# A change to a kernel

A Trainium2 kernel in raw Bass. Each change is traced through the code before it is run; then its result is given, and at the end why.

## The inputs

The reference program's inputs, by name, type and shape:

~~~text
x: float32 [64, 64, 256]
ctx_2048: float32 [64, 64, 256]
mask_Bx1xSxS2_ff0: float32 [64, 1, 64, 64]
mask_BxS2_ik0: int32 [64, 64]
L0_xattn_Wn: float32 [64, 64]
L0_xattn_bn: float32 [64]
L0_xattn_Wm: float32 [64, 64]
L0_xattn_bm: float32 [64]
L0_xattn_Wl: float32 [64, 64]
L0_xattn_bl: float32 [64]
L0_xattn_Wo: float32 [64, 64]
L0_xattn_bo: float32 [64]
L1_xattn_Wq: float32 [256, 256]
L1_xattn_bq: float32 [256]
L1_xattn_Wk: float32 [256, 64]
L1_xattn_bk: float32 [64]
L1_xattn_Wv: float32 [256, 64]
L1_xattn_bv: float32 [64]
L1_xattn_Wo: float32 [256, 256]
L1_xattn_bo: float32 [256]
L1_xattn_gamma: float32 [256]
L1_xattn_beta: float32 [256]
L2_xattn_q_w: float32 [256, 256]
L2_xattn_q_b: float32 [256]
L2_xattn_kv_w: float32 [256, 512]
L2_xattn_kv_b: float32 [512]
L2_xattn_out_w: float32 [256, 256]
L2_xattn_out_b: float32 [256]
L2_xattn_postnorm_w: float32 [256]
L2_xattn_mlp_w1: float32 [256, 1024]
L2_xattn_mlp_b1: float32 [1024]
L2_xattn_mlp_w2: float32 [1024, 256]
L2_xattn_mlp_b2: float32 [256]
L3_xattn_ln1_w: float32 [256]
L3_xattn_ln1_b: float32 [256]
L3_xattn_ln2_w: float32 [256]
L3_xattn_ln2_b: float32 [256]
L3_xattn_maa_x: float32 [256]
L3_xattn_maa_w1: float32 [256, 160]
L3_xattn_maa_w2: float32 [5, 32, 256]
L3_xattn_maa_stack: float32 [1, 5, 256]
L3_xattn_time_decay: float32 [256]
L3_xattn_td_w1: float32 [256, 64]
L3_xattn_td_w2: float32 [64, 256]
L3_xattn_u: float32 [32, 8, 1]
L3_xattn_Wr: float32 [256, 256]
L3_xattn_Wk: float32 [256, 256]
L3_xattn_Wv: float32 [256, 256]
L3_xattn_Wg: float32 [256, 256]
L3_xattn_Wo: float32 [256, 256]
L3_xattn_gn_w: float32 [256]
L3_xattn_gn_b: float32 [256]
L3_xattn_ffn_maa_k: float32 [256]
L3_xattn_ffn_maa_r: float32 [256]
L3_xattn_Wfk: float32 [256, 256]
L3_xattn_Wfr: float32 [256, 256]
L3_xattn_Wfv: float32 [256, 256]
~~~

## The kernel

This version passes the check below. Parts that the changes do not touch are left out, as marked.

~~~python
from contextlib import ExitStack
import concourse.bass as bass
from concourse import mybir
from concourse.alu_op_type import AluOpType as ALU
F32 = mybir.dt.float32
I32 = mybir.dt.int32
ACT = mybir.ActivationFunctionType
X = mybir.AxisListType.X
B, L, E = 64, 64, 256
NB = 8
NP = NB // 2
GROUPS = B // NB
TOK = NB * L
KT = E // 128
KVH, GQ, HD1 = 8, 4, 8
HD2, KEYS = 16, 2 * L
HPT = 128 // HD2
HID = 4 * E
HS = 8
NMIX, DM, DD = 5, 32, 64
LP = L + 1
SOFT = 6
MASKED = -1.0e30
def _vector_rows():
    rows, at = {}, 0
    for name, n in (("bn", 1), ("bm", 1), ("bl", 1), ("bo", 1), ("bq", GQ), ("bk", 1), ("bv", 1),
                    ("gamma", 2), ("beta", 2), ("q_b", 2), ("k_b", 2), ("v_b", 2), ("post", 2), ("b1", HID // 128),
                    ("ln1_w", 2), ("ln1_b", 2), ("ln2_w", 2), ("ln2_b", 2), ("maa_x", 2), ("maa", 2 * NMIX),
                    ("decay", 2), ("u", 2), ("gn_w", 2), ("gn_b", 2), ("ffn_k", 2), ("ffn_r", 2)):
        rows[name] = (at, n)
        at += n
    return rows, at
def build(nc, a, out):
    with ExitStack() as ctx:
        def sb(name, shape, dt=F32):
            return ctx.enter_context(nc.sbuf_tensor(name, shape, dt))
        sems = {}
        def sig(name):
            if name not in sems:
                sems[name] = ctx.enter_context(nc.semaphore(name))
            return sems[name]
        banks = [ctx.enter_context(nc.psum_tensor(f"bank{i}", [128, 512], F32)) for i in range(8)]
        RINGS = {"score": [0, 1], "turn": [2, 3, 4, 5], "late": [6, 7]}
# ... lines 44 to 48 left out
        def fill(pe, ring, tile):
            b = RINGS[ring][turns.get(ring, 0) % len(RINGS[ring])]
            turns[ring] = turns.get(ring, 0) + 1
            n = fills.get(b, 0)
            if n:
                pe.wait_ge(sig(f"bank{b}_free"), n)
            fills[b] = n + 1
            place[tile] = (b, n + 1)
            return banks[b], sig(f"bank{b}_full")
# ... lines 58 to 63 left out
            def link(ins):
                count[0] += 1
                ins.then_inc(sig(name), 1)
                eng.wait_ge(sig(name), count[0])
# ... lines 68 to 71 left out
        pick = sb("pick", [128, HS, 128])
# ... lines 73 to 76 left out
        ones2 = sb("ones2", [128, 48])
# ... lines 78 to 82 left out
        def v(name, n=0):
            return vec[:, ROWS[name][0] + n:ROWS[name][0] + n + 1]
# ... lines 85 to 87 left out
        wv1 = sb("wv1", [128, KT, KVH * HD1])
        wo1 = sb("wo1", [128, 2, E])
        wq2 = sb("wq2", [128, KT, E])
        wkv2 = sb("wkv2", [128, KT, 2 * E])
        wo2 = sb("wo2", [128, KT, E])
# ... lines 93 to 103 stand in the diff
        row_gamma = sb("row_gamma", [128, E])
        x0 = sb("x0", [128, NP, E])
        c0 = sb("c0", [128, NP, E])
        mask1 = sb("mask1", [128, NB, L])
        mask2 = sb("mask2", [128, NB, KEYS])
        s0 = sb("s0", [128, KT, NB, HS])
        hT = sb("hT", [128, KT, NB, 2, L])
# ... lines 111 to 117 left out
        qring = sb("qring", [128, 2, KT, HPT // 2, L])
        seg_max = sb("seg_max", [128, SOFT, 8])
        vbd = sb("vbd", [128, NB, 4, 48])
# ... lines 121 to 123 left out
        late = sb("late", [128, 10856])
# ... lines 125 to 134 left out
        def cut(t, at, *shape):
            n = 1
            for size in shape:
                n *= size
            flat = t[:, at:at + n]
            if len(shape) == 1:
                return flat
            names = "abcde"[:len(shape)]
            return flat.rearrange(f"p ({' '.join(names)}) -> p {' '.join(names)}",
                                  **{k: size for k, size in zip(names, shape)})
# ... lines 145 to 154 left out
        pT1 = cut(early, 0, 2, 4, 2, GQ, L)
        pT2 = cut(early, 0, 4, 2, KT, 2, 128)
        attended = cut(early, 6144, 2, 2, 2 * L)
        over = cut(early, 6656, 2, 256)
        kT1 = cut(early, 0, NP, L)
        kbd = cut(early, 4096, NP, KVH, L)
        x1T = cut(early, 8192, 2, KT, 2, 2, L)
        q1 = cut(early, 9216, NP, GQ, L)
        k2T = cut(early, 4096, KT, NB, KEYS)
        q2T = cut(early, 7168, KT, NB, L)
# ... lines 165 to 167 left out
        gT = cut(early, 0, HID // 128, TOK)
        xnT = cut(early, 7168, 2, KT, TOK // 2)
        PT = NB * LP
        xh3 = cut(late, 3120, NP, E)
        xaP = cut(late, 5168, KT, NB, LP)
        sx = cut(late, 6208, KT, TOK)
        kP = cut(late, 0, KT, NB, LP)
        vP = cut(late, 1040, KT, NB, LP)
        wP = cut(late, 2080, KT, NB, LP)
        rT = cut(late, 3120, KT, TOK)
        gg = cut(late, 4144, KT, TOK)
        xm = cut(late, 7232, 2, KT, TOK)
        xf = cut(late, 9280, 2, TOK)
# ... lines 181 to 183 left out
        rs = cut(late, 8808, 2, 512)
        ruk = cut(late, 9832, KT, TOK)
        sq = cut(late, 6192, KT, TOK)
        rgn = cut(late, 7216, KT, TOK)
        ogT = cut(late, 8240, KT, TOK)
# ... lines 189 to 197 stand in the diff
            return a[name].rearrange("b c t -> (b c) t").rearrange("(n p q) t -> n q p t", p=NP, q=128)
        x_in, c_in = nat("x"), nat("ctx_2048")
        out_v = out.rearrange("b c t -> (b c) t").rearrange("(n p q) t -> n q p t", p=NP, q=128)
        mask1_in = a["mask_Bx1xSxS2_ff0"].rearrange("(n b) o l s -> n (o l) b s", b=NB)
        mask2_in = a["mask_BxS2_ik0"].rearrange("(n b) s -> n b s", b=NB)
# ... lines 203 to 205 left out
        def load_ahead(act, after, wait_for_context, wait_for_input):
            wait_for_context()
            act.dma_start(c0[:, :, :], c_in[after]).then_inc(sig("c0_in"), 16)
            for rows in (slice(0, 64), slice(64, 128)):
                act.dma_start(mask1[rows, :, :], mask1_in[after]).then_inc(sig("mask1_in"), 16)
# ... lines 211 to 216 left out
        def normalize_ahead(dve, link):
# ... lines 218 to 229 left out
            for n in range(2 * NP):
                dst, src = (ch, c0) if n < NP else (xh0, x0)
                nc.vector.tensor_scalar(dst[:, n % NP, :], src[:, n % NP, :], mv[:, n, 0:1], rstd[:, n:n + 1],
                                        ALU.subtract, ALU.mult).then_inc(sig("ahead_ready"), 1)
        new_block()
        with nc.Block() as block:
            @block.gpsimd
            def _(pool):
                link = linker(pool, "pool_step")
# ... lines 239 to 245 stand in the diff
                nc.gpsimd.memset(ones32[:, 0:16], 1.0)
                nc.gpsimd.memset(ones32[:, 16:32], 0.0)
                nc.gpsimd.memset(ones32[:, 32:48], 1.0)
                link(nc.gpsimd.memset(mask2[:, :, :], 0.0))
                pool.sem_inc(sig("zeroed"), 1)
                def band(t, shape, step, width):
# ... lines 252 to 254 left out
                    link(nc.gpsimd.affine_select(out=t, in_=t, compare_op=ALU.is_ge, fill=0.0, base=0,
                                                 pattern=pattern, channel_multiplier=1))
                    link(nc.gpsimd.affine_select(out=t, in_=t, compare_op=ALU.is_ge, fill=0.0, base=width - 1,
# ... lines 258 to 264 left out
                srcs = [("gamma", "L1_xattn_gamma"), ("beta", "L1_xattn_beta"), ("q_b", "L2_xattn_q_b"),
                        ("post", "L2_xattn_postnorm_w"), ("b1", "L2_xattn_mlp_b1"), ("ln1_w", L3 + "ln1_w"),
                        ("ln1_b", L3 + "ln1_b"), ("ln2_w", L3 + "ln2_w"), ("ln2_b", L3 + "ln2_b"),
                        ("maa_x", L3 + "maa_x"), ("decay", L3 + "time_decay"), ("gn_w", L3 + "gn_w"),
                        ("gn_b", L3 + "gn_b"), ("ffn_k", L3 + "ffn_maa_k"), ("ffn_r", L3 + "ffn_maa_r")]
# ... lines 270 to 272 left out
                r, n = ROWS["maa"]
# ... lines 274 to 308 left out
            def _(act):
# ... lines 310 to 313 left out
                for n, w in enumerate(SQUARE):
                    act.dma_start(cut(early, 512 * n, KT, E), a[f"L3_xattn_{w}"].rearrange("(k p) n -> p k n", p=128)).then_inc(sig("square_in"), 16)
                act.dma_start(wo2[:, :, :], a["L2_xattn_out_w"].rearrange("(k p) n -> p k n", p=128)).then_inc(sig("plain_in"), 16)
                for t, name in ((cut(late, 512, KT, E), "L1_xattn_Wq"), (wk1, "L1_xattn_Wk"), (wv1, "L1_xattn_Wv"), (wq2, "L2_xattn_q_w"),
                                (wkv2, "L2_xattn_kv_w"), (w1, "L2_xattn_mlp_w1"), (w2, "L2_xattn_mlp_w2"),
                                (maa1, "L3_xattn_maa_w1"), (td1, "L3_xattn_td_w1")):
                    act.dma_start(t[:, :, :], a[name].rearrange("(k p) n -> p k n", p=128)).then_inc(sig("plain_in"), 16)
                for j in range(4):
                    for s in range(2):
                        for k in range(2):
# ... lines 324 to 333 stand in the diff
                act.wait_ge(sig("plain_in"), 16 * (1 + 9 + 16 + 5 + 1))
                act.sem_inc(sig("plain_all"), 1)
            @block.tensor
            def _(pe):
                pe.wait_ge(sig("bands"), 1)
                pe.wait_ge(sig("rows_all"), 1)
                pe.wait_ge(sig("more_rows_in"), 16 * (15 + 2))
                t, full = fill(pe, "turn", "vec")
                nc.tensor.transpose(t[:, 0:128], vrows, ident[:, :]).then_inc(full, 1)
                pe.wait_ge(sig("conv_in"), 128)
                t, full = fill(pe, "turn", "conv")
                for n, w in enumerate(conv):
# ... lines 346 to 348 left out
                for n, w in enumerate(SQUARE):
                    t, full = fill(pe, "turn", w)
# ... lines 351 to 358 left out
                t, full = fill(pe, "turn", "row1")
# ... lines 360 to 362 left out
                t, full = fill(pe, "turn", "row2")
# ... lines 364 to 367 left out
            def _(dve):
# ... lines 369 to 371 left out
                nc.vector.tensor_tensor(kvmask[:, :], block8[:, 0:8, 0], block8[:, 8:16, 0], ALU.add)
                nc.vector.tensor_tensor(hmask4[:, :], hmask[:, 0:HPT // 2], hmask[:, HPT // 2:HPT], ALU.add)
                nc.vector.tensor_copy(ones2[:, 16:32], half[:, :, :].rearrange("p a b -> p (a b)"))
                link(nc.vector.scalar_tensor_tensor(out=center8[:, :], in0=flat8, scalar=-1.0 / HS, in1=ident[:, :], op0=ALU.mult, op1=ALU.add))
                for j in range(HS):
                    nc.vector.tensor_copy(pick[:, j, :].rearrange("p (h j) -> p h j", j=HS)[:, :, j], block8[:, :, j])
# ... lines 378 to 381 left out
                for w in ("gn_w", "gn_b"):
                    r = ROWS[w][0]
                    nc.vector.tensor_scalar(vec[:, r:r + 2], vec[:, r:r + 2], 0.5, None, ALU.mult)
                bias = cut(late, 1024, 3, 128)
                for n, col in enumerate((v("bv"), v("v_b", 0), v("v_b", 1))):
                    ins = nc.vector.tensor_copy(bias[:, n, :], col.broadcast_to([128, 128]))
                ins.then_inc(sig("bias_spread"), 1)
                t, free = take(dve, "conv")
                for n, w in enumerate(conv):
                    ins = nc.vector.tensor_copy(conv[w][:, :], t[:, 128 * n:128 * n + 128])
# ... lines 392 to 402 stand in the diff
                t, free = take(dve, "row2")
                link(nc.vector.tensor_tensor(row2[:, :], t[:, 0:E], row2[:, :], ALU.add))
                dve.sem_inc(free, 1)
                for t in (row2, row_b2):
                    nc.vector.tensor_tensor(t[:, :], t[:, :], cut(late, 1536, E), ALU.add)
# ... lines 408 to 412 left out
                    lo = nums[0]
                    for n, m in zip(nums, nums[1:] + [None]):
                        if m != n + 1:
                            pool.sem_clear(range(lo, n + 1))
                            lo = m
# ... lines 418 to 426 stand in the diff
            due.setdefault(int(at), []).append(stage)
            at += PACE.get(stage, 1.0 if stage[0] == "scan" else 1.6)
        U0 = 2 * NP
        UNITS = 4 * NP
        A1 = U0 + 6
# ... lines 432 to 439 left out
        def group_block(now, before, after):
# ... lines 441 to 451 left out
            with nc.Block() as block:
                @block.sync
                def _(sp):
                    if now is not None:
                        sp.dma_start(mask2[:, :, 0:L].bitcast(I32), mask2_in[now].unsqueeze(0).broadcast_to([128, NB, L])).then_inc(sig("mask2_in"), 16)
# ... lines 457 to 472 left out
                def _(pe):
                    mm, tr = nc.tensor.matmul, nc.tensor.transpose
                    def product(tile, cols, terms, ring="turn"):
                        t, full = fill(pe, ring, tile)
                        for n, (lhsT, rhs) in enumerate(terms):
                            ins = mm(t[0:lhsT_cols(lhsT), 0:cols], lhsT, rhs, start=n == 0, stop=n == len(terms) - 1)
                        ins.then_inc(full, 1)
                    def flip(tile, src, ring="turn"):
                        for k in range(KT):
                            t, full = fill(pe, ring, (tile, k))
# ... lines 483 to 485 left out
                    def natural(tile, q, lhsT, rhs, ring="turn"):
                        t, full = fill(pe, ring, (tile, q))
                        for p in range(2):
                            for k, r in enumerate(rhs):
                                ins = mm(t[:, E * p:E * p + E], lhsT(2 * q + p, k), r, start=k == 0, stop=k == len(rhs) - 1)
# ... lines 491 to 498 stand in the diff
                        def mixed(n, w):
                            pe.wait_ge(sig("xm_ready"), KT * (n + 1))
                            square(w, lambda k: xm[:, (n + 1) % 2, k, :])
                        def project(w, moving):
                            for q in range(2):
                                natural(stage, q, lambda p, k: moving[:, k, 128 * p:128 * p + 128], [wt[w][:, k, :] for k in range(KT)], "late")
                        if stage == "turn":
# ... lines 506 to 514 stand in the diff
                            mix(MIXES[int(stage[4])])
                        elif stage == "td":
                            pe.wait_ge(sig("xm_ready"), KT)
                            product("td", 512, [(td1[:, k, :], xm[:, 1, k, :]) for k in range(KT)], "late")
                        elif stage == "decay":
                            pe.wait_ge(sig("td_ready"), 1)
                            for m in range(KT):
                                product((stage, m), 512, [(td2[:, 128 * m:128 * m + 128], xf[:, 1, :])], "late")
# ... lines 523 to 530 left out
                        elif stage == "bonus":
                            for k in range(KT):
                                pe.wait_ge(sig("ruk_ready"), k + 1)
                                product((stage, k), 512, [(block8[:, :, :], ruk[:, k, :])], "late")
                        elif stage[0] == "scan":
                            n = stage[1] - 3
                            if 0 <= n < KT * HS:
                                k, j = n // HS, n % HS
                                if j == 0:
                                    t, full = fill(pe, "late", ("o3", k))
# ... lines 541 to 544 left out
                                mm(t[:, :], pick[:, j, :], rs[:, j % 2, :], start=j == 0, stop=j == HS - 1).then_inc(
                                    full if j == HS - 1 else sig("rs_used"), 1)
                        elif stage == "center":
                            for k in range(KT):
                                pe.wait_ge(sig("o3_ready"), k + 1)
                                product((stage, k), 512, [(center8[:, :], ruk[:, k, :])], "late")
                        elif stage == "variance":
                            for k in range(KT):
                                pe.wait_ge(sig("sq_ready"), k + 1)
                                product((stage, k), 512, [(block8[:, :, :], sq[:, k, :])], "late")
                        elif stage == "project":
                            pe.wait_ge(sig("ogT_ready"), KT)
                            project("Wo", ogT)
                        elif stage == "turn 2":
# ... lines 559 to 569 stand in the diff
                    step, rest = beside(layer3)
                    if now is None:
                        rest()
                        return
                    step()
                    for q in range(2):
                        product(("mm", q), 512, [(conv["Wm"][:, :], ch[:, 2 * q:2 * q + 2, :])])
                    for q in range(2):
                        product(("mn", q), 512, [(conv["Wn"][:, :], xh0[:, 2 * q:2 * q + 2, :])])
                    step()
                    for q in range(2):
                        t, full = fill(pe, "turn", ("ml", q))
                        for p in range(2):
                            for s in range(2):
                                ins = mm(t[:, 256 * p + 128 * s:256 * p + 128 * s + 128], c0[:, 2 * q + p, 128 * s:128 * s + 128],
# ... lines 585 to 589 left out
                    HALVES = (slice(0, 64), slice(64, 128))
                    def side_by_side(tiles, steps, operands):
                        held = [fill(pe, "score", tile) for tile in tiles]
                        width = 512 // steps
                        for n in range(steps):
                            for half, (t, full) in enumerate(held):
                                lhsT, rhs = operands(n, half)
                                ins = mm(t[:, width * n:width * n + width], lhsT, rhs, start=True, stop=True)
# ... lines 598 to 604 left out
                    def turn0(u):
                        pe.wait_ge(sig("p0_ready"), u + 1)
                        pe.wait_ge(sig("p0b_ready"), u + 1)
                        t, full = fill(pe, "turn", ("t0", u))
# ... lines 609 to 611 left out
                    def value0(p):
                        pe.wait_ge(sig("pT0_ready"), 2 * p + 2)
                        pe.wait_ge(sig("ml_ready"), p // 2 + 1)
                        t, full = fill(pe, "turn", ("o0", p))
                        for b in range(2):
                            for s in range(2):
                                ins = mm(t[64 * b:64 * b + 64, 0:E], mlT[:, p, s, 64 * b:64 * b + 64], pT0[:, p % 2, b, :, s, :],
                                         start=s == 0, stop=s == 1)
                        ins.then_inc(full, 1)
                    def layer0(i):
# ... lines 622 to 627 left out
                        if i >= 7 and (i - 7) % 2 == 0 and (i - 7) // 2 < NP:
                            p = (i - 7) // 2
                            pe.wait_ge(sig("mo_ready"), p + 1)
                            product(("x1", p), E, [(conv["Wo"][:, :], mo[:, p, :])])
                    def turn_half(tile, src, h):
                        t, full = fill(pe, "turn", (tile, h))
# ... lines 634 to 637 left out
                    def keys1():
                        pe.wait_ge(sig("cT_ready"), KT)
                        t, full = fill(pe, "turn", "k1")
                        for b in range(2):
                            for k in range(KT):
                                ins = mm(t[64 * b:64 * b + 64, 0:256], wk1[:, k, :], hT[:, k, b::2, 0, :], start=k == 0, stop=k == KT - 1)
                        ins.then_inc(full, 1)
                    def values1():
                        t, full = fill(pe, "turn", "v1")
                        for b in range(NB):
                            r = 64 * (b % 2)
                            for k in range(KT):
                                ins = mm(t[r:r + 64, 64 * (b // 2):64 * (b // 2) + 64], hT[:, k, b, 0, :], wv1[:, k, :], start=k == 0, stop=k == KT - 1)
                        ins.then_inc(full, 1)
                    def queries1(h):
                        pe.wait_ge(sig("x1T_ready"), h + 1)
                        t, full = fill(pe, "turn", ("q1", h))
                        for g in range(GQ):
                            for b in range(2):
                                for k in range(KT):
                                    ins = mm(t[64 * b:64 * b + 64, 128 * g:128 * g + 128], wq1[:, k, g, :], x1T[:, h, k, :, b, :],
# ... lines 659 to 661 left out
                    def queries2(q):
                        pe.wait_ge(sig("lT_ready"), KT * (q + 1))
                        t, full = fill(pe, "turn", ("q2", q))
                        for h in range(KT):
                            for k in range(KT):
                                ins = mm(t[:, 256 * h:256 * h + 256], wq2[:, k, 128 * h:128 * h + 128], hT[:, k, 4 * q:4 * q + 4, 1, :],
                                         start=k == 0, stop=k == KT - 1)
                        ins.then_inc(full, 1)
                    def keys2(q):
                        for h in range(KT):
                            product(("k2", h, q), 512, [(kv[:, 0, k, 128 * h:128 * h + 128], hT[:, k, 4 * q:4 * q + 4, :, :]) for k in range(KT)])
                    def values2(q):
                        for p in (2 * q, 2 * q + 1):
                            t, full = fill(pe, "turn", ("v2", p))
                            for b in range(2):
                                for k in range(KT):
                                    ins = mm(t[:, 256 * b:256 * b + 256], hT[:, k, 2 * p + b, :, :], kv[:, 1, k, :], start=k == 0, stop=k == KT - 1)
# ... lines 679 to 721 left out
                    def pair(c):
# ... lines 723 to 728 left out
                        for value in range(2):
                            for b in range(2):
                                at = 256 * value + 128 * b
# ... lines 732 to 745 left out
                    def project(c):
                        pe.wait_ge(sig("at_ready"), c + 1)
                        product(("out", c), E, [(attended[:, c % 2, n, :], wo1[:, n, :] if c < NP else wo2[:, n, :]) for n in range(2)])
# ... lines 749 to 776 left out
                def _(act):
# ... lines 778 to 784 left out
                    def rsqrt(dst, src, eps, scale, name):
                        tables(LOG_EXP)
                        link(af(dst, src, ACT.Ln, bias=eps[:, :], scale=scale))
                        af(dst, dst, ACT.Exp, scale=-0.5).then_inc(sig(name), 1)
                    def batches(ap):
                        return ap.rearrange("p (b l) -> p b l", l=L)
                    def drain(tile, dst, src, func, name, **kw):
# ... lines 792 to 795 left out
                    def layer3(stage):
# ... lines 797 to 801 left out
                        elif stage == "turn":
                            for k in range(KT):
                                drain((stage, k), xaP[:, k, :, 1:LP], lambda t: batches(t[:, :]), ACT.Identity, "xaP_ready",
                                      bias=v("ln1_b", k), scale=v("ln1_w", k))
                        elif stage == "maa":
                            tables(TANH, GELU)
                            drain("maaA", xf[:, 0, :], whole, ACT.Tanh, "xf_ready")
                            drain("maaB", xf[0:DM, 1, :], lambda t: t[0:DM, :], ACT.Tanh, "xf_ready")
                        elif stage == "k":
                            for k in range(KT):
                                drain((stage, k), kP[:, k, :, 1:LP], lambda t: batches(t[:, :]), ACT.Identity, "kP_ready")
                        elif stage == "td":
                            tables(TANH, GELU)
                            drain("td", xf[64:64 + DD, 1, :], lambda t: t[0:DD, :], ACT.Tanh, "td_ready")
                        elif stage == "decay":
                            tables(LOG_EXP, TANH)
                            for k in range(KT):
                                drain((stage, k), wP[:, k, :, 1:LP], lambda t: batches(t[:, :]), ACT.Exp, "decay_read", bias=v("decay", k))
                            for k in range(KT):
                                af(wP[:, k, :, 1:LP], wP[:, k, :, 1:LP], ACT.Exp, scale=-1.0).then_inc(sig("wP_ready"), 1)
                        elif stage == "v":
                            for k in range(KT):
                                drain((stage, k), vP[:, k, :, 1:LP], lambda t: batches(t[:, :]), ACT.Identity, "vP_ready")
# ... lines 825 to 835 left out
                        elif stage == "center":
                            for k in range(KT):
                                t, free = take(act, (stage, k))
                                af(ogT[:, k, :], t[:, :], ACT.Identity).then_inc(sig("oc_ready"), 1)
# ... lines 840 to 842 left out
                        elif stage == "variance":
                            tables(LOG_EXP)
                            for k in range(KT):
                                drain((stage, k), rgn[:, k, :], whole, ACT.Ln, "var_read", bias=eps5[:, :], scale=1.0 / HS)
                            for k in range(KT):
                                af(rgn[:, k, :], rgn[:, k, :], ACT.Exp, scale=-0.5).then_inc(sig("rgn_ready"), 1)
# ... lines 849 to 851 left out
                        elif stage == "turn 2":
                            for k in range(KT):
                                drain((stage, k), xcP[:, k, :, 1:LP], lambda t: batches(t[:, :]), ACT.Identity, "xcP_ready",
# ... lines 855 to 878 left out
                    for k in range(KT):
                        drain(("cT", k), hT[:, k, :, 0, :], lambda t: batches(t[:, :]), ACT.Identity, "cT_ready")
# ... lines 881 to 914 left out
                    def between(i):
                        for h in range(2):
                            r = slice(2 * h, 2 * h + 2)
# ... lines 918 to 922 left out
                            if i == A1 + 8 * h + 17:
                                t, free = take(act, ("lT", h))
                                for k in range(KT):
                                    ins = af(hT[:, k, 4 * h:4 * h + 4, 1, :], batches(t[:, 256 * k:256 * k + 256]), ACT.Identity,
# ... lines 927 to 974 left out
                def _(dve):
                    link = linker(dve, "dve_step")
                    tt, ts, stt = nc.vector.tensor_tensor, nc.vector.tensor_scalar, nc.vector.scalar_tensor_tensor
# ... lines 978 to 980 left out
                    def batches(ap):
                        return ap.rearrange("p (b l) -> p b l", l=L)
                    def flat(ap):
                        return ap.rearrange("p n e -> p (n e)")
                    def moments(srcs, st, out_mv, name):
                        for n, s in enumerate(srcs):
# ... lines 987 to 992 left out
                    def normalize(dst, src, m, r, name):
                        for p in range(NP):
                            ts(dst[:, p, :], src[:, p, :], m[:, p, 0:1], r[:, p:p + 1], ALU.subtract, ALU.mult).then_inc(sig(name), 1)
                    def layer3(stage):
                        def mix(n, f):
                            if n:
                                filled({1: "maaB", 2: "td", 3: ("k", 1), 4: ("v", 1)}[n])
                            for k in range(KT):
                                t, free = take(dve, (stage, k))
                                m = xm[:, (n + 1) % 2, k, :]
                                link(stt(out=m, in0=t[:, :], scalar=v("maa", 2 * f + k), in1=sx[:, k, :], op0=ALU.add, op1=ALU.mult))
                                dve.sem_inc(free, 1)
                                tt(batches(m), batches(m), xaP[:, k, :, 1:LP], ALU.add).then_inc(sig("xm_ready"), 1)
                        def scan(n):
# ... lines 1007 to 1010 left out
                            nc.vector.tensor_tensor_scan(sj[:, n % 2, :], wP[:, k, :, :].rearrange("p b t -> p (b t)"), aj[:, n % 2, :], 0.0,
                                                         ALU.mult, ALU.add).then_inc(sig("sj_ready"), 1)
                        def read(n):
# ... lines 1014 to 1021 left out
                            tt(batches(rs[:, n % 2, :]), batches(rT[:, k, :]),
                               sj[:, n % 2, :].rearrange("p (b t) -> p b t", t=LP)[:, :, 0:L], ALU.mult).then_inc(sig("rs_ready"), 1)
                        def heads(k):
                            t, free = take(dve, ("o3", k))
                            link(tt(ruk[:, k, :], t[:, :], ruk[:, k, :], ALU.add))
                            dve.sem_inc(free, 1)
                            dve.sem_inc(sig("o3_ready"), 1)
                        if stage == "moments":
                            moments([x3[:, p, :] for p in range(NP)], stats3, mv3, "stats3_ready")
                        elif stage == "normalize":
                            dve.wait_ge(sig("rstd3_ready"), 1)
                            normalize(xh3, x3, mv3, rstd3, "xh3_ready")
                        elif stage == "shift":
# ... lines 1035 to 1044 stand in the diff
                        elif stage == "r u k":
                            dve.wait_ge(sig("rT_ready"), KT)
                            dve.wait_ge(sig("wP_ready"), KT)
                            dve.wait_ge(sig("kP_ready"), KT)
                            dve.wait_ge(sig("tanh_g"), KT)
                            for k in range(KT):
                                link(stt(out=gg[:, k, :], in0=gg[:, k, :], scalar=1.0, in1=ruk[:, k, :], op0=ALU.add, op1=ALU.mult))
                                stt(out=batches(ruk[:, k, :]), in0=batches(rT[:, k, :]), scalar=v("u", k),
                                    in1=kP[:, k, :, 1:LP], op0=ALU.mult, op1=ALU.mult).then_inc(sig("ruk_ready"), 1)
                        elif stage == "bonus":
                            dve.wait_ge(sig("vP_ready"), KT)
                            for k in range(KT):
                                t, free = take(dve, (stage, k))
                                link(tt(batches(ruk[:, k, :]), batches(t[:, :]), vP[:, k, :, 1:LP], ALU.mult))
# ... lines 1059 to 1062 left out
                                scan(n)
                            if 1 <= n < KT * HS + 1:
                                read(n - 1)
                            if n in (HS + 2, 2 * HS + 2):
                                heads(n // HS - 1)
                        elif stage == "gate":
# ... lines 1069 to 1077 stand in the diff
                                link(tt(flat(x4[:, 2 * q:2 * q + 2, :]), t[:, :], flat(x3[:, 2 * q:2 * q + 2, :]), ALU.add))
                                dve.sem_inc(free, 1)
                        elif stage == "moments 2":
                            moments([x4[:, p, :] for p in range(NP)], stats3, mv3, "stats4_ready")
# ... lines 1082 to 1096 stand in the diff
                                dve.wait_ge(sig("thn_ready"), q + 1)
                                th = flat(thn[:, 2 * q:2 * q + 2, :])
                                link(stt(out=th, in0=th, scalar=1.0, in1=t[:, :], op0=ALU.add, op1=ALU.mult))
                                dve.sem_inc(free, 1)
                                stt(out=th, in0=th, scalar=0.5, in1=flat(x4[:, 2 * q:2 * q + 2, :]),
                                    op0=ALU.mult, op1=ALU.add).then_inc(sig("out_ready"), 2)
# ... lines 1103 to 1107 left out
                    for q in range(2):
                        t, free = take(dve, ("mn", q))
                        link(ts(flat(mn[:, 2 * q:2 * q + 2, :]), t[:, :], v("bn"), None, ALU.add))
# ... lines 1111 to 1120 left out
                    def layer0(i):
# ... lines 1122 to 1136 left out
                        if i >= 6 and (i - 6) % 2 == 0 and (i - 6) // 2 < NP:
                            p = (i - 6) // 2
                            t, free = take(dve, ("o0", p))
                            link(ts(mo[:, p, :], t[:, 0:E], v("bl"), None, ALU.add))
                            dve.sem_inc(free, 1)
                            dve.sem_inc(sig("mo_ready"), 1)
                        if i >= 8 and (i - 8) % 2 == 0 and (i - 8) // 2 < NP:
                            p = (i - 8) // 2
                            t, free = take(dve, ("x1", p))
                            link(stt(out=x0[:, p, :], in0=t[:, 0:E], scalar=v("bo"), in1=x0[:, p, :], op0=ALU.add, op1=ALU.add))
# ... lines 1147 to 1150 left out
                    def masked(u):
# ... lines 1152 to 1156 left out
                        mask, segs, n = (mask1[:, 2 * (u // 4) + u % 2, :], KVH, L) if u < UNITS else (mask2[:, (u - UNITS) // 2, :], 4, KEYS)
                        stt(out=cuts(u, soft[:, u % SOFT, :]), in0=cuts(u, t[:, :]), scalar=HD1 ** -0.5 if u < UNITS else 1.0 / HD2,
                            in1=mask.unsqueeze(1).broadcast_to([128, segs, n]), op0=ALU.mult, op1=ALU.add).then_inc(free, 1)
# ... lines 1160 to 1164 left out
                    def one_query(b):
                        if b >= 2:
                            filled(("s", UNITS + 2 * b - 3))
                        tt(qring[:, b % 2, :, :, :], q2T[:, :, b, :].unsqueeze(2).broadcast_to([128, KT, HPT // 2, L]),
                           hmask4[:, :].unsqueeze(1).unsqueeze(3).broadcast_to([128, KT, HPT // 2, L]), ALU.mult).then_inc(sig("qring_ready"), 1)
                    def divide(c):
# ... lines 1171 to 1174 left out
                        link(tt(attended[:, c % 2].rearrange("p g (b l) -> p b g l", b=2), t[:, 256:512].rearrange("p (b g l) -> p b g l", b=2, g=2),
                                over[:, c % 2, :].rearrange("p (b g l) -> p b g l", b=2, g=2), ALU.mult))
                        dve.sem_inc(free, 1)
                        dve.sem_inc(sig("at_ready"), 1)
                    def add(c):
# ... lines 1180 to 1182 left out
                        link(tt(xr[:, p, :], t[:, 0:E], xr[:, p, :], ALU.add))
                        dve.sem_inc(free, 1)
                        dve.sem_inc(sig("x_added"), 1)
                    def normalized(i):
                        for h in range(2):
                            if i == A1 + 8 * h + 16:
                                dve.wait_ge(sig("rstd1_ready"), h + 1)
                                for p in (2 * h, 2 * h + 1):
                                    ts(xh[:, p, :], xr[:, p, :], mv[:, p, 0:1], rstd[:, p:p + 1], ALU.subtract, ALU.mult).then_inc(sig("xh1_ready"), 1)
                            if i == A2 + 8 * h + 16:
                                dve.wait_ge(sig("rstd2_ready"), h + 1)
                                for p in (2 * h, 2 * h + 1):
                                    ts(xh[:, p, :], xr[:, p, :], rstd[:, p:p + 1], None, ALU.mult).then_inc(sig("xh2_ready"), 1)
                    def between(i):
                        if i == U0 + 2:
                            t, free = take(dve, "k1")
                            link(ts(kT1[:, :, :].rearrange("p n s -> p (n s)"), t[:, 0:256], v("bk"), None, ALU.add))
                            dve.sem_inc(free, 1)
                            dve.sem_inc(sig("kT1_ready"), 1)
                        if i == U0 + 6:
                            t, free = take(dve, "v1")
                            for b in range(2):
                                for h in range(2):
                                    src = t[64 * b:64 * b + 64, 0:256].rearrange("p (n j h d) -> p h n j d", n=NP, h=2, d=HD1)[:, h]
                                    ins = nc.vector.tensor_copy(vbd[64 * h:64 * h + 64, b::2, :, 16 + 8 * h:24 + 8 * h], src)
                            link(ins)
                            dve.sem_inc(free, 1)
                        for h in range(2):
                            r = slice(2 * h, 2 * h + 2)
                            if i == 4 * h + 12:
                                t, free = take(dve, ("q1", h))
                                link(tt(q1[:, r, :, :], t[:, :].rearrange("p (g n l) -> p n g l", g=GQ, n=2),
                                        bq_rows.unsqueeze(1).unsqueeze(3).broadcast_to([128, 2, GQ, L]), ALU.add))
                                dve.sem_inc(free, 1)
                                dve.sem_inc(sig("q1_ready"), 1)
                            if i == A1 + 8 * h + 15:
                                moments([xr[:, p, :] for p in (2 * h, 2 * h + 1)], stats[:, r, :], mv[:, r, :], "stats1_ready")
                            if i == A1 + 8 * h + 18:
                                t, free = take(dve, ("q2", h))
                                for k in range(KT):
                                    ins = ts(q2T[:, k, 4 * h:4 * h + 4, :], batches(t[:, 256 * k:256 * k + 256]), v("q_b", k), None, ALU.add)
# ... lines 1224 to 1262 left out
                def _(pool):
                    link = linker(pool, "pool_step")
                    tt, ts = nc.gpsimd.tensor_tensor, nc.gpsimd.tensor_scalar
                    def layer3(stage):
                        def products(n):
# ... lines 1268 to 1274 left out
                            tt(aj[:, n % 2, :], kP[:, k, :, :].rearrange("p b t -> p (b t)"), vj[:, n % 3, :], ALU.mult).then_inc(sig("kv_done"), 1)
                            pool.wait_ge(sig("kv_done"), n + 1)
                            nc.gpsimd.tensor_copy(aj[:, n % 2, :].rearrange("p (b t) -> p b t", t=LP)[:, :, 0], s0[:, k, :, n % HS]).then_inc(sig("aj_ready"), 1)
                        if stage == "turn":
# ... lines 1279 to 1283 left out
                            pool.sem_inc(sig("edge3_ready"), 1)
# ... lines 1285 to 1290 left out
                        elif stage == "normalize 2":
# ... lines 1292 to 1295 left out
                            pool.sem_inc(sig("edge4_ready"), 1)
# ... lines 1297 to 1302 left out
                    def subtract(u):
# ... lines 1304 to 1306 left out
                        tt(s, s, seg_max[:, u % SOFT, 0:segs].unsqueeze(2).broadcast_to([128, segs, 512 // segs]),
                           ALU.subtract).then_inc(sig("sub"), 1)
                    for i in range(END):
                        step()
                        if i < U0:
                            pool.wait_ge(sig("rden0_ready"), i + 1)
                            s = soft[:, i % SOFT, 0:256]
                            ts(s, s, rden0[:, i, 0:1], None, ALU.mult).then_inc(sig("p0_ready"), 1)
                        if unit(i) >= 0:
                            subtract(unit(i))
                        for p in range(NP):
                            if i == U0 + 2 + p:
                                pool.wait_ge(sig("kT1_ready"), 1)
                                tt(kbd[:, p, :, :], kT1[:, p, :].unsqueeze(1).broadcast_to([128, KVH, L]),
                                   kvmask[:, :].unsqueeze(2).broadcast_to([128, KVH, L]), ALU.mult).then_inc(sig("kbd_ready"), 1)
                            if i == U0 + 5 + p:
                                pool.wait_ge(sig("x1_ready"), p + 1)
                                tt(xr[:, p, :], x0[:, p, :], row1[:, :], ALU.add).then_inc(sig("xr_ready"), 1)
                            if i == A1 + 8 * (p // 2) + 17:
                                pool.wait_ge(sig("xh1_ready"), p + 1)
                                link(tt(x0[:, p, :], xh[:, p, :], row_gamma[:, :], ALU.mult))
                                tt(xr[:, p, :], x0[:, p, :], row2[:, :], ALU.add).then_inc(sig("xr_ready"), 1)
                            if i == A2 + 8 * (p // 2) + 17:
                                pool.wait_ge(sig("xh2_ready"), p + 1)
                                tt(xr[:, p, :], x0[:, p, :], row_b2[:, :], ALU.add).then_inc(sig("xr3_ready"), 1)
                        if i == A1 + UNITS:
                            nc.gpsimd.memset(v2_flat[:, :, 16:32], 0.0).then_inc(sig("v2_zero"), 1)
                        if i == A1:
                            pool.wait_ge(sig("mask2_in"), 16)
                            m = mask2[:, :, 0:L]
                            ts(m, m.bitcast(I32), 0, MASKED, ALU.is_equal, ALU.mult).then_inc(sig("mask2_ready"), 1)
# ... lines 1338 to 1366 left out
~~~

## The check

Each version is built for the chip and then run in the instruction-level simulator with its race detector on. The run must end, and the outputs must be finite and agree with the reference within bounds. A version can fail by a data race, a semaphore race, a deadlock, NaN or inf, wrong values, a read of memory that it has not written, or a refusal by the build. The simulator fills memory that was never written with NaN and refuses most reads of bytes that still belong to an earlier tile.

## Change 1, to the kernel above

~~~diff
--- before.py
+++ after.py
@@ -93,11 +93,13 @@
         w1 = sb("w1", [128, KT, HID])
         w2 = sb("w2", [128, HID // 128, E])
         maa1 = sb("maa1", [128, KT, NMIX * DM])
-        maa2 = sb("maa2", [128, NMIX, E])
+        maa2 = sb("maa2", [128, 2, E])
         td1 = sb("td1", [128, KT, DD])
         td2 = sb("td2", [128, E])
         SQUARE = ("Wr", "Wk", "Wv", "Wg", "Wo", "Wfk", "Wfr", "Wfv")
         wt = {w: sb(f"t_{w}", [128, KT, E]) for w in SQUARE}
+        maa1_back = sb("maa1_back", [128, KT, NMIX * DM])
+        wback = {w: sb(f"b_{w}", [128, KT, E]) for w in ("Wfk", "Wfr")}
         row1 = sb("row1", [128, E])
         row2 = sb("row2", [128, E])
         row_b2 = sb("row_b2", [128, E])
@@ -189,9 +191,6 @@
         x4 = cut(late, 3120, NP, E)
         xh4 = cut(late, 4144, NP, E)
         xcP = cut(late, 0, KT, NB, LP)
-        sx2 = cut(late, 1040, KT, TOK)
-        xk2 = cut(late, 5168, KT, TOK)
-        xr2 = cut(late, 6192, KT, TOK)
         kkT = cut(late, 7216, KT, TOK)
         thn = cut(late, 9264, NP, E)
         def nat(name):
@@ -239,7 +238,7 @@
                 link(nc.gpsimd.memset(vrows, 0.0))
                 for w in conv.values():
                     nc.gpsimd.memset(w[:, :], 0.0)
-                for t in (maa2, td2, vbd, pick, ones2):
+                for t in (td2, vbd, pick, ones2):
                     nc.gpsimd.memset(t[:, :] if len(t.shape) == 2 else t[tuple([slice(None)] * len(t.shape))], 0.0)
                 nc.gpsimd.memset(eps5[:, :], 1e-5)
                 nc.gpsimd.memset(eps6[:, :], 1e-6)
@@ -324,10 +323,9 @@
                             r = 32 * j + 16 * s + 8 * k
                             act.dma_start(wo1[r:r + 8, :, :], a["L1_xattn_Wo"].rearrange("(k g d) n -> k d g n", g=GQ, d=HD1)[
                                 2 * j + k][:, 2 * s:2 * s + 2, :]).then_inc(sig("plain_in"), 16)
-                act.dma_start(maa2[:, 0, :][0:32], a["L3_xattn_maa_w2"][0]).then_inc(sig("plain_in"), 16)
-                for f in range(1, NMIX):
+                for f in range(NMIX):
                     r = 32 * (f % 4)
-                    act.dma_start(maa2[r:r + 32, f, :], a["L3_xattn_maa_w2"][f]).then_inc(sig("plain_in"), 16)
+                    act.dma_start(maa2[r:r + 32, f // 4, :], a["L3_xattn_maa_w2"][f]).then_inc(sig("plain_in"), 16)
                 act.dma_start(td2[64:64 + DD, :], a["L3_xattn_td_w2"]).then_inc(sig("plain_in"), 16)
                 deviations_ahead(act, link)
                 act.wait_ge(sig("mask1_in"), 32)
@@ -392,11 +390,21 @@
                 ins.then_inc(free, 1)
                 for w in SQUARE:
                     t, free = take(dve, w)
-                    nc.vector.tensor_copy(wt[w][:, :, :].rearrange("p k n -> p (k n)"), t[:, :]).then_inc(free, 1)
+                    link(nc.vector.tensor_copy(wt[w][:, :, :].rearrange("p k n -> p (k n)"), t[:, :]))
+                    dve.sem_inc(free, 1)
                 dve.wait_ge(sig("plain_all"), 1)
                 for k in range(KT):
                     nc.vector.tensor_copy(wq1[:, k, :, :].rearrange("p g (h d) -> p h g d", d=HD1),
                                           cut(late, 512, KT, KVH, GQ, HD1)[:, k])
+                for w, f in (("Wfk", "ffn_k"), ("Wfr", "ffn_r")):
+                    for k in range(KT):
+                        ins = nc.vector.tensor_scalar(wback[w][:, k, :], wt[w][:, k, :], v(f, k), None, ALU.mult)
+                for k in range(KT):
+                    ins = nc.vector.tensor_scalar(maa1_back[:, k, :], maa1[:, k, :], v("maa_x", k), None, ALU.mult)
+                link(ins)
+                nc.vector.tensor_tensor(maa1[:, :, :], maa1[:, :, :], maa1_back[:, :, :], ALU.subtract)
+                for w in wback:
+                    nc.vector.tensor_tensor(wt[w][:, :, :], wt[w][:, :, :], wback[w][:, :, :], ALU.subtract)
                 dve.wait_ge(sig("spread_all"), 1)
                 t, free = take(dve, "row1")
                 nc.vector.tensor_tensor(row1[:, :], t[:, 0:E], row1[:, :], ALU.add).then_inc(free, 1)
@@ -418,9 +426,9 @@
         SCANS = KT * HS + 3
         STAGES = (["moments", "normalize", "turn", "shift", "maa", "mix 0", "mix 1", "td", "k", "mix 2", "decay", "v",
                    "mix 3", "mix 4", "r", "g", "r u k", "bonus"] + [("scan", n) for n in range(SCANS)] +
-                  ["center", "variance", "gate", "project", "moments 2", "normalize 2", "turn 2", "shift 2", "ffn k", "ffn r", "ffn v"])
+                  ["center", "variance", "gate", "project", "moments 2", "normalize 2", "turn 2", "ffn k", "ffn r", "ffn v"])
         MIXES = (1, 0, 2, 3, 4)
-        PACE = {"r u k": 2.2, "shift": 2.2, "maa": 2.2, "gate": 2.4, "shift 2": 2.2,
+        PACE = {"r u k": 2.2, "shift": 2.2, "maa": 2.2, "gate": 2.4,
                 "mix 4": 1.0, "r": 1.0, "v": 1.0, "decay": 1.0, "td": 1.2}
         due, at = {}, 0.0
         for stage in STAGES:
@@ -491,8 +499,9 @@
                         ins.then_inc(full, 1)
                     def layer3(stage):
                         def mix(f):
+                            rows = slice(32 * (f % 4), 32 * (f % 4) + 32)
                             for m in range(KT):
-                                product((stage, m), 512, [(maa2[:, f, 128 * m:128 * m + 128], xf[:, f // 4, :])], "late")
+                                product((stage, m), 512, [(maa2[rows, f // 4, 128 * m:128 * m + 128], xf[rows, f // 4, :])], "late")
                         def square(w, moving):
                             for m in range(KT):
                                 product((stage, m), 512, [(wt[w][:, k, 128 * m:128 * m + 128], moving(k)) for k in range(KT)], "late")
@@ -506,9 +515,11 @@
                             pe.wait_ge(sig("xh3_ready"), NP)
                             flip(stage, xh3, "late")
                         elif stage == "maa":
-                            pe.wait_ge(sig("x1m_ready"), KT)
-                            product("maaA", 512, [(maa1[:, k, 0:128], xm[:, 0, k, :]) for k in range(KT)], "late")
-                            product("maaB", 512, [(maa1[:, k, 128:160], xm[:, 0, k, :]) for k in range(KT)], "late")
+                            pe.wait_ge(sig("edge3_ready"), 1)
+                            pe.wait_ge(sig("xaP_ready"), KT)
+                            for tile, cols in (("maaA", slice(0, 128)), ("maaB", slice(128, 160))):
+                                product(tile, 512, [(w[:, k, cols], xaP[:, k, :, at:at + L])
+                                                    for w, at in ((maa1, 1), (maa1_back, 0)) for k in range(KT)], "late")
                         elif stage[0:3] == "mix":
                             pe.wait_ge(sig("xf_ready"), 2)
                             pe.wait_ge(sig("xf_zero"), 1)
@@ -559,11 +570,21 @@
                             pe.wait_ge(sig("xh4_ready"), NP)
                             flip(stage, xh4, "late")
                         elif stage == "ffn k":
-                            pe.wait_ge(sig("xk2_ready"), KT)
-                            square("Wfk", lambda k: xk2[:, k, :])
+                            pe.wait_ge(sig("edge4_ready"), 1)
+                            pe.wait_ge(sig("xcP_ready"), KT)
+                            for m in range(KT):
+                                product((stage, m), 512, [(w["Wfk"][:, k, 128 * m:128 * m + 128], xcP[:, k, :, at:at + L])
+                                                          for w, at in ((wt, 1), (wback, 0)) for k in range(KT)], "late")
                         elif stage == "ffn r":
-                            pe.wait_ge(sig("xr2_ready"), KT)
-                            project("Wfr", xr2)
+                            for q in range(2):
+                                t, full = fill(pe, "late", (stage, q))
+                                for p in range(2):
+                                    terms = [(w, at, k) for w, at in ((wt, 1), (wback, 0)) for k in range(KT)]
+                                    for n, (w, at, k) in enumerate(terms):
+                                        for b in range(2):
+                                            ins = mm(t[64 * b:64 * b + 64, E * p:E * p + E], xcP[:, k, 4 * q + 2 * p + b, at:at + L], w["Wfr"][:, k, :],
+                                                     start=n == 0, stop=n == len(terms) - 1)
+                                ins.then_inc(full, 1)
                         elif stage == "ffn v":
                             pe.wait_ge(sig("kk_ready"), KT)
                             project("Wfv", kkT)
@@ -1035,10 +1056,8 @@
                             dve.wait_ge(sig("edge3_ready"), 1)
                             for k in range(KT):
                                 dve.wait_ge(sig("xaP_ready"), k + 1)
-                                s = batches(sx[:, k, :])
-                                link(tt(s, xaP[:, k, :, 0:L], xaP[:, k, :, 1:LP], ALU.subtract))
-                                stt(out=batches(xm[:, 0, k, :]), in0=s, scalar=v("maa_x", k), in1=xaP[:, k, :, 1:LP],
-                                    op0=ALU.mult, op1=ALU.add).then_inc(sig("x1m_ready"), 1)
+                                ins = tt(batches(sx[:, k, :]), xaP[:, k, :, 0:L], xaP[:, k, :, 1:LP], ALU.subtract)
+                            link(ins)
                         elif stage[0:3] == "mix":
                             n = int(stage[4])
                             mix(n, MIXES[n])
@@ -1069,9 +1088,9 @@
                             for k in range(KT):
                                 dve.wait_ge(sig("oc_ready"), k + 1)
                                 dve.wait_ge(sig("rgn_ready"), k + 1)
-                                link(tt(ogT[:, k, :], ogT[:, k, :], rgn[:, k, :], ALU.mult))
-                                link(ts(ogT[:, k, :], ogT[:, k, :], v("gn_w", k), v("gn_b", k), ALU.mult, ALU.add))
-                                tt(ogT[:, k, :], ogT[:, k, :], gg[:, k, :], ALU.mult).then_inc(sig("ogT_ready"), 1)
+                                link(stt(out=ogT[:, k, :], in0=ogT[:, k, :], scalar=v("gn_w", k), in1=rgn[:, k, :], op0=ALU.mult, op1=ALU.mult))
+                                stt(out=ogT[:, k, :], in0=ogT[:, k, :], scalar=v("gn_b", k), in1=gg[:, k, :],
+                                    op0=ALU.add, op1=ALU.mult).then_inc(sig("ogT_ready"), 1)
                         elif stage == "project":
                             for q in range(2):
                                 t, free = take(dve, (stage, q))
@@ -1082,15 +1101,6 @@
                         elif stage == "normalize 2":
                             dve.wait_ge(sig("rstd4_ready"), 1)
                             normalize(xh4, x4, mv3, rstd3, "xh4_ready")
-                        elif stage == "shift 2":
-                            dve.wait_ge(sig("edge4_ready"), 1)
-                            for k in range(KT):
-                                dve.wait_ge(sig("xcP_ready"), k + 1)
-                                s = batches(sx2[:, k, :])
-                                link(tt(s, xcP[:, k, :, 0:L], xcP[:, k, :, 1:LP], ALU.subtract))
-                                for dst, name in ((xk2, "k"), (xr2, "r")):
-                                    stt(out=batches(dst[:, k, :]), in0=s, scalar=v(f"ffn_{name}", k), in1=xcP[:, k, :, 1:LP],
-                                        op0=ALU.mult, op1=ALU.add).then_inc(sig(f"x{name}2_ready"), 1)
                         elif stage == "ffn v":
                             for q in range(2):
                                 t, free = take(dve, (stage, q))
~~~

### Trace

1. The diff, hunk by hunk:
 - `maa2` shrinks to `[128, 2, E]`, and `maa1_back` and `wback` are added.
 - The views `sx2`, `xk2`, `xr2` go.
 - `maa2` leaves the zeroing loop.
 - The `maa2` loads become one loop with slot `f // 4`.
 - Setup DVE: `wt` copies are linked, `wback` and `maa1_back` are formed, and `maa1` and two `wt` are reduced.
 - `STAGES` and `PACE` lose "shift 2".
 - PE `mix` uses 32 rows.
 - PE "maa" reads `xaP` twice instead of `xm`.
 - PE "ffn k" and "ffn r" read `xcP`.
 - DVE "shift" writes only `sx`.
 - DVE "gate" is two instructions.
 - DVE "shift 2" is removed.

2. Space. `maa2` falls from 5·256·4 = 5120 B to 2048 B. `maa1_back` adds 2·160·4 = 1280 B and `wback` adds 2·2048 = 4096 B. Net growth is 2304 B per partition. `late` keeps 10856 columns. The size of `early` and many other buffers are left out, so the total cannot be formed. This stays as a modest residual risk.

3. Does every `maa2` byte read have a writer now that no memset covers it? The loads write f=0: rows 0–31 slot 0; f=1: 32–63; f=2: 64–95; f=3: 96–127; f=4: rows 0–31 slot 1. The reads are `maa2[rows, f // 4, ...]` with `rows = 32 * (f % 4)`, which are the same ranges. Five DMAs replace 1 + 4, so `16 * (1 + 9 + 16 + 5 + 1)` still counts right. The unwritten rows 32–127 of slot 1 are never read.

4. Are the 32-row matmuls legal and correct? Both operands start at the same row: 0, 32, 64 or 96. The Trainium skill's TensorE page gives exactly those start partitions for a row tile. `xf[:, 0, :]` holds `maaA`, 128 columns for mixes 0–3; `xf[0:DM, 1, :]` holds `maaB`, mix 4. So f=3 reads rows 96–127 and f=4 reads rows 0–31 of slot 1, both written before `xf_ready` reaches 2.
 The PSUM page warns about different row tiles in one bank at once. One mix puts m=0 and m=1 into banks 6 and 7 alternately, and each refill of a bank waits on `bank{b}_free`, so its earlier fill has been drained by a reader. That warning does not apply.
 "td" still multiplies the whole of `xf[:, 1, :]` by `td2`, which stays in the zeroing loop.

5. Setup DVE: can a subtract overtake the multiply that reads its input? `wt[w]` is now linked after every copy, so the `wback` multiplies see landed data. `maa1` arrives by DMA and `dve.wait_ge(sig("plain_all"), 1)` stands above. The six multiplies end in `link(ins)`; VectorE is a strict FIFO, so the last completing covers the five before. The subtracts follow.
 Does `vec` hold the factors? `maa_x`, `ffn_k` and `ffn_r` are all in `srcs`. The line that writes `vec` is among those left out, but `v("bv")` is read earlier in this same stream. The 0.5 scaling touches only `gn_w` and `gn_b`.
 The changed `free` increment follows the link, so the bank is freed only after the copy. PE uses of the folded weights are in later blocks.

6. Algebra of "maa". Before: xa + m·(prev − xa), then times W. After: (W − mW) at offset 1, plus mW at offset 0. Offset 1 is the token itself and offset 0 the previous one, as `sx = xaP[0:L] − xaP[1:LP]` confirms. Each product has four terms with n=0 starting and n=3 stopping, a moving operand of 8·64 = 512 elements. Column widths are 128 and 32, matching the two drains.

7. Ordering for "maa". Column 0 comes from Pool, guarded by `edge3_ready` at 1; columns 1..64 come from ACT, guarded by `xaP_ready` at KT = 2. Both producers are in the earlier stage "turn", so no cycle arises.
 Who may overwrite `xaP` while PE reads? DVE reads it through "mix 4", after taking PE tiles of mixes that PE issues behind "maa"; matmuls complete in program order. Later overlaps such as `sq` at 6192 come after that.
 Mix 1 writes `xm[:, 0]` after `filled("maaB")`, a stricter wait than now needed.

8. DVE "shift" no longer links k=0's subtract on its own. `link(ins)` after k=1 covers k=0 by FIFO, and mix reads `sx` only afterwards. `x1m_ready` has no printed waiter left.

9. "ffn k": same algebra with `wt`/`wback` and `xcP`, 4 terms, waits `edge4_ready` 1 and `xcP_ready` 2. The DVE waits removed with "shift 2" guarded only its own reads of `xcP`. "ffn r" follows on PE after those same waits.

10. "ffn r" accumulates two groups interleaved in one bank. Could the start of b=1 clear b=0's bits? b=0 writes partitions 0–63, b=1 writes 64–127; the PSUM rule clears only the quadrants written, so they are independent. For p=1 the start clears bits of finished p=0 columns but not their data, and nothing more is added there. Tokens: q=1, p=1, b=1 gives batch 4+2+1 = 7; the old code used tokens 384–511 for pair 3, whose second half is batch 7. First trip gives batch 0 on partitions 0–63. The last `ins` on PE increments `full` once, and in-order completion covers b=0.

11. Lifetimes of `xcP` (0–1039). "ffn k" drains to `kkT` at 7216 and thn sits at 9264, so neither touches it. The next writer of that range is the following layer-3 pass.

12. "gate": (oc·gn_w·rgn + gn_b)·gg equals the old chain. The first result is linked before the second reads it, and `ogT_ready` still rises once per k.

13. Dropping "shift 2" from `STAGES` moves later stages earlier by 2.2 steps, in the same order on every engine, and each wait still points to the same or an earlier stage. The ACT lines for "ffn k" and "ffn r" are left out, but tile names `(stage, m)` and `(stage, q)` are kept.

14. Weighing. No race, missing writer or wrong index was found. The riskiest new access is the interleaved column groups of "ffn r", closed by `t[64 * b:64 * b + 64, ...]` falling in separate quadrants. What remains is 2304 B of growth against an unknown total, and a builder refusal of the new operands. The forecast is a pass.

Verdict before the run: it passes the check (chance of passing: 80 in 100).

### Result

The version passed the check. It also gave the right result on a Trainium2 chip.

## Why change 1 passed

A near version failed with a data race:

~~~text
RaceCondition: Single-core race (core 0)
READ(t_Wfk) without proper synchronization with prior op WRITE(t_Wfk) which is DVE instruction #52, but this READ is only synchronized with DVE instructions through #50.
Prior Instruction I-327 : DVE TensorCopy wait:S[bank5_full]>=2 out=[dt.float32@t_Wfk_set:[[512, 128], [1, 512]]] in=[dt.float32@bank5_set:[[512, 128], [1, 512]]]  update:S[bank5_free]++1
[cut]
~~~

From that version to this one:

~~~diff
--- before.py
+++ after.py
@@ -391,5 +391,6 @@
                 for w in SQUARE:
                     t, free = take(dve, w)
-                    nc.vector.tensor_copy(wt[w][:, :, :].rearrange("p k n -> p (k n)"), t[:, :]).then_inc(free, 1)
+                    link(nc.vector.tensor_copy(wt[w][:, :, :].rearrange("p k n -> p (k n)"), t[:, :]))
+                    dve.sem_inc(free, 1)
                 dve.wait_ge(sig("plain_all"), 1)
                 for k in range(KT):
~~~

The weakest place is the setup stream on the Vector engine. The change adds a reader of freshly copied weights on the engine that copies them: `nc.vector.tensor_scalar(wback[w][:, k, :], wt[w][:, k, :], v(f, k), None, ALU.mult)`. Before the change no printed Vector instruction in this stream read `wt` after the copies.

The line that keeps it right is `link(nc.vector.tensor_copy(wt[w]...))`: `link` increments the step semaphore at the copy's completion and makes the Vector queue wait for it. `dve.sem_inc(free, 1)` then frees the bank only after the copy has landed.

The near version had `.then_inc(free, 1)` on the copy, which tells only the Tensor engine. Its message names the pair's write, the copy from `bank5` into `t_Wfk` that updates `bank5_free` (Vector instruction #52), and says the read is synchronized only through #50. The reader is likely the first `Wfk` multiply; the cut message does not print it.

The rule comes from the message and from the Trainium skill's VectorE page: queue order and the drain do not make a same-engine read after write safe. `dve.wait_ge(sig("plain_all"), 1)` waits for DMAs and covers no copy.

The trace in hindsight. Step 5 decided it: "`wt[w]` is now linked after every copy, so the `wback` multiplies see landed data." That is the pair the near version's message reports.

Step 4 is false in one sentence: the stage "td" multiplies `td1` by `xm`, and it is "decay" that multiplies the whole of `xf[:, 1, :]` by `td2`. Its point stands, because `td2` stays in the zeroing loop.

Step 13's "moves later stages earlier by 2.2 steps" holds for the value `at`, and the stages that move are the three after "shift 2": "ffn k", "ffn r" and "ffn v". `due` takes `int(at)`, so each of them moves by two or three whole steps.

The pass settles the space doubt of step 2 and the builder doubt of step 14. Step 5's `vec` writer, step 11's next writer of the `xcP` range and step 13's ACT drains rested on lines left out.

To carry over. When a change makes a Vector instruction read what an earlier Vector instruction wrote, check for a wait on the writer's completion or an explicit drain by the Vector queue itself; an increment that only another engine waits for does not by itself order the pair.
